# A change to a kernel

A Trainium2 kernel in raw Bass. Each change is traced through the code before it is run; then its result is given, and at the end why.

## The inputs

From the reference program:

~~~python
kernel_name = 'mk_adj_ffn_d2_adj_r2_b71f40'
~~~

The reference program's inputs, by name, type and shape:

~~~text
x: float32 [32, 256, 128]
adj: float32 [32, 256, 256]
L0_gnn_w_se: float32 [3, 128]
L0_gnn_b_se: float32 [3]
L0_gnn_conv1_w: float32 [128, 128, 1]
L0_gnn_bn1_g: float32 [128]
L0_gnn_bn1_b: float32 [128]
L0_gnn_bn1_m: float32 [128]
L0_gnn_bn1_v: float32 [128]
L0_gnn_conv2_w: float32 [128, 128, 17]
L0_gnn_bn2_g: float32 [128]
L0_gnn_bn2_b: float32 [128]
L0_gnn_bn2_m: float32 [128]
L0_gnn_bn2_v: float32 [128]
L0_gnn_w_msg: float32 [128, 128]
L0_gnn_b_msg: float32 [128]
L0_gnn_w_ih: float32 [384, 256]
L0_gnn_b_ih: float32 [384]
L0_gnn_w_hh: float32 [384, 128]
L0_gnn_b_hh: float32 [384]
L0_ffn_W_in: float32 [128, 644]
L0_ffn_conv_w: float32 [384, 4]
L0_ffn_conv_b: float32 [384]
L0_ffn_dt_bias: float32 [4]
L0_ffn_A_log: float32 [4]
L0_ffn_D: float32 [4]
L0_ffn_norm_w: float32 [256]
L0_ffn_W_out: float32 [256, 128]
L0_ffn_W_lin: float32 [128, 128]
L0_ffn_b_lin: float32 [128]
L1_gnn_weight: float32 [128, 128]
L1_gnn_bias: float32 [128]
L1_ffn_router_w: float32 [8, 128]
L1_ffn_w1: float32 [8, 341, 128]
L1_ffn_w2: float32 [8, 128, 341]
L1_ffn_w3: float32 [8, 341, 128]
~~~

## The kernel

This version passes the check below. Parts that the changes do not touch are left out, as marked.

~~~python
from contextlib import ExitStack
import concourse.bass as bass
from concourse import mybir
F32 = mybir.dt.float32
F32R = mybir.dt.float32r
ACT = mybir.ActivationFunctionType
ALU = mybir.AluOpType
AX = mybir.AxisListType
P = 128
BS = 32
N = 256
T = 4
G = 2
S = T * P
STEPS = BS * N // S
NT = STEPS * T
EPS = 1e-5
# ... lines 18 to 20 left out
    def back(self, lag):
        q = self.p - lag
        return Step(self.u + q // self.mod, q % self.mod, self.steps, self.mod)
    def live(self):
        return not isinstance(self.t, int) or 0 <= self.t < self.steps
def run_steps(eng, body, lags, steps=STEPS, mod=2):
    head = lags // mod + 1
    for t in range(mod * head):
        body(Step(t // mod, t % mod, steps, mod))
    with eng.Fori(head, steps // mod) as u:
        for p in range(mod):
            body(Step(u, p, steps, mod))
    for t in range(steps, steps + lags):
        body(Step(t // mod, t % mod, steps, mod))
def need(eng, sem, count):
    if isinstance(count, int) and count <= 0:
        return
    eng.wait_ge(sem, count)
def hold(eng, sem, count):
    need(eng, sem, count)
    if not isinstance(count, int):
        eng.nop(nofuse=True)
class Pair:
    def __init__(self, hi, lo):
        self.hi, self.lo = hi, lo
# ... lines 46 to 48 left out
    pe.matmul(out, lhsT.hi, rhs.hi, start=start, stop=False)
    pe.matmul(out, lhsT.hi, rhs.lo, start=False, stop=False)
    return pe.matmul(out, lhsT.lo, rhs.hi, start=False, stop=stop)
class Phase:
# ... lines 53 to 58 left out
    def sb(self, name, shape, dt=F32):
        return self.ctx.enter_context(self.nc.sbuf_tensor(self.name + name, shape, dt))
    def pair(self, name, shape):
        return Pair(self.sb(name + "_hi", shape, F32R), self.sb(name + "_lo", shape, F32R))
    def psum(self, name, shape):
        return self.ctx.enter_context(self.nc.psum_tensor(self.name + name, shape, F32))
    def sem(self, name):
        self.sems.append(self.nc.alloc_semaphore(name=self.name + name))
        return self.sems[-1]
def column(v):
    return v.rearrange("(p a) -> p a", a=1)
def spread(v, parts=P):
    return bass.AP(v.tensor, v.offset, [[0, parts]] + list(v.ap))
# ... lines 72 to 87 left out
def gnn_phase(nc, x_dram, adjT_dram, adj_dram, w, X, deg, eye):
    TAPS = 17
# ... lines 90 to 92 left out
    MS = M + EVEN - 1
# ... lines 94 to 97 left out
    with ExitStack() as ctx:
        ph = Phase(nc, ctx, "g_")
        sb, pair, sem = ph.sb, ph.pair, ph.sem
# ... lines 101 to 110 left out
        vecs = sb("vecs", [P, 14])
# ... lines 112 to 115 left out
        minus_half = sb("minus_half", [P, 4])
# ... lines 117 to 125 left out
        xs = pair("xs", [P, 2, S])
# ... lines 127 to 129 left out
        hs = pair("hs", [P, G, MS])
# ... lines 131 to 167 left out
        p_z = ph.psum("p_z", [P, S])
# ... lines 169 to 171 left out
        consts = sem("consts")
# ... lines 173 to 189 left out
        ghn_done, gh_ready, r_done, z_done, n_done = (sem(s) for s in ("ghn_done", "gh_ready", "r_done", "z_done", "n_done"))
        tr_ready, tz_ready, rg_ready, u_ready, tn_ready, d_ready, g_ready, hT_ready = (
            sem(s) for s in ("tr_ready", "tz_ready", "rg_ready", "u_ready", "tn_ready", "d_ready", "g_ready", "hT_ready"))
        back_done, x_updated = sem("back_done"), sem("x_updated")
        weights = [(w_lr, w["w_lr"]), (conv1, w["conv1T"]), (w_msg, w["w_msgT"]), (conv2, w["conv2T"]), (w_hh, w["w_hhT"]), (w_ih, w["w_ihT"])]
        FIRST, CONV2 = 3, 3
        stages = [sb(f"stage{k}", [P, dst.hi.shape[1]]) for k, (dst, _) in enumerate(weights)]
        w_in = [sem(f"w_in{k}") for k in range(len(weights))]
# ... lines 198 to 202 left out
            def body(s):
                if s.live():
                    hold(sp, mv_done, T * (s.t - 1))
                    sp.dma_start(X[:, bass.ts(s.t, T), :], x_dram[bass.ts(s.t, T)].rearrange("t p d -> p t d")).then_inc(x_in[s.p], 16)
                    hold(sp, masked, s.t - 1)
                    sp.dma_start(adjT[:, s.p], adjT_dram[bass.ts(s.t, G)].rearrange("g (a m) n -> m g a n", m=P)).then_inc(adj_in[s.p], 16)
                    hold(sp, deg_done, T * (s.t - 1))
                    sp.dma_start(adj[:, s.p], adj_dram[bass.ts(s.t, G)].rearrange("g (a n) m -> n (g a) m", n=P)).then_inc(rows_in[s.p], 16)
                if isinstance(s.t, int) and s.t == 0:
                    sp.dma_start(b_msg[:], spread(w["b_msg"])).then_inc(loaded, 16)
# ... lines 213 to 243 left out
            def body(s):
                a, b = s.back(1), s.back(2)
                if s.live():
                    layer_norm_rstd(pool, s, mv, veps, minus_half, rstd, mv_done, veps_done, rstd_done, xn_ready)
                if a.live():
                    need(pool, t1_ready, a.t + 1)
                    hold(pool, left_ready, a.t)
                    pool.tensor_scalar(t2[:], t1[:], lr_cols[:, 1:2], lr_cols[:, 2:3], ALU.mult, ALU.add).then_inc(t2_ready, 1)
                    pool.wait_ge(t2_ready, a.t + 1)
                    pool.tensor_tensor(q[:], t1[:], t2[:], ALU.mult).then_inc(q_ready, 1)
                    pool.wait_ge(h1_hi_f, 2 * (a.t + 1))
                    pool.tensor_tensor(hsf[:], h1f[:, 1, :, 0:MS], h1f[:, 0, :, 1:1 + MS], ALU.add).then_inc(hs_ready, 1)
                    pool.wait_ge(hs_hi, a.t + 1)
                    need(pool, conv2_done, 2 * a.t)
                    pool.tensor_tensor(hs.lo[:], hsf[:], hs.hi[:].bitcast(F32), ALU.subtract).then_inc(hs_split, 1)
                if b.live():
                    pool.wait_ge(tn_ready, b.t + 1)
                    need(pool, g_ready, b.t)
                    pool.tensor_tensor(xd[:], xf[:, b.p], tn[:], ALU.subtract).then_inc(d_ready, 1)
# ... lines 263 to 430 left out
        def _(pe):
            pe.wait_ge(w_split_first, FIRST)
            pe.wait_ge(bn_ready, 11)
            def body(s):
# ... lines 435 to 506 left out
            run_steps(pe, body, 2)
HEADS = 4
HD = 64
DI = HEADS * HD
# ... lines 511 to 524 stand in the diff
def dt_phase(nc, w, X, XT, table, deg, dinv, next_weights, cum_dram, eye):
    PAIR = 2 * T
    PAIRS = NT // PAIR
    COLS = NT * HEADS
    with ExitStack() as ctx:
        ph = Phase(nc, ctx, "t_")
        sb, sem = ph.sb, ph.sem
        w_dt = sb("w_dt", [P, HEADS])
        b_lin = sb("b_lin", [P, P])
        dt_bias, A_log, A_neg = (sb(s, [P, HEADS]) for s in ("dt_bias", "A_log", "A_neg"))
        upper, ones = sb("upper", [P, P]), sb("ones", [P, P])
        minus_half = sb("minus_half", [P, PAIR])
        eps = sb("eps", [P, 1])
# ... lines 538 to 542 left out
        cum, total = sb("cum", flat), sb("total", flat)
# ... lines 544 to 547 left out
        p_cum, p_total = ph.psum("p_cum", flat), ph.psum("p_total", flat)
# ... lines 549 to 553 left out
        def live(k):
            return 0 <= k < PAIRS
        @block.sync
        def _(sp):
# ... lines 558 to 564 left out
            rows = cum_dram.rearrange("h (c t p) -> c t h p", c=2, p=P)
# ... lines 566 to 571 left out
        def _(pool):
# ... lines 573 to 577 left out
            for k in range(PAIRS + 1):
# ... lines 579 to 585 left out
                if live(b):
# ... lines 587 to 589 left out
                    xt = X[:, b * PAIR:(b + 1) * PAIR, :]
                    pool.tensor_tensor(xt, xt, bb, ALU.add).then_inc(q["biased"], 1)
        @block.scalar
        def _(act):
            act.preload_act_table_set("natural_log_exp_and_others")
            act.wait_ge(q["consts"], 3)
            act.activation(logs[:], deg[:], ACT.Ln, bias=eps[:, 0:1]).then_inc(q["logs_done"], 1)
            act.wait_ge(q["logs_done"], 1)
            act.activation(rough[:], logs[:], ACT.Exp, scale=-0.5).then_inc(q["rough_done"], 1)
            act.wait_ge(q["loaded"], 16 * 5)
            act.activation(A_neg[:], A_log[:], ACT.Exp).then_inc(q["A_ready"], 1)
            for k in range(PAIRS):
                for h in range(2):
                    act.wait_ge(q["xT_done"], 2 * k + h + 1)
                    act.activation(XT[:, (2 * k + h) * S:(2 * k + h + 1) * S], p_xT[k % 2][:, h], ACT.Copy).then_inc(q["XT_ready"], 1)
            act.wait_ge(q["u_ready"], 1)
            act.activation(absu[:], u[:], ACT.Abs).then_inc(q["e_ready"], 1)
            act.wait_ge(q["e_ready"], 1)
            act.activation(e[:], absu[:], ACT.Exp, scale=-1.0).then_inc(q["e_ready"], 1)
# ... lines 609 to 615 stand in the diff
            act.activation(turned[:], p_turned[:], ACT.Copy).then_inc(q["turned_ready"], 1)
        @block.vector
        def _(dve):
            for k in range(PAIRS + 1):
                a = k - 1
                if live(k):
                    need(dve, q["rstd_done"], k - 1)
                    for j in range(PAIR):
                        dve.bn_stats(stats[:, k % 2, j, :], X[:, k * PAIR + j, :]).then_inc(q["stats_done"], 1)
# ... lines 625 to 627 left out
                if live(a):
                    need(dve, q["xT_done"], 2 * (a - 1))
                    dve.wait_ge(q["rstd_done"], a + 1)
                    for j in range(PAIR):
                        dve.tensor_scalar(xn[:, a % 2, j, :], X[:, a * PAIR + j, :], mv[:, a % 2, j, 0:1], rstd[:, a % 2, j:j + 1],
                                          ALU.subtract, ALU.mult).then_inc(q["xn_ready"], 1)
                if k == 2:
                    dve.wait_ge(q["rough_done"], 1)
                    dve.wait_ge(q["consts"], 3)
                    dve.scalar_tensor_tensor(out=vr[:], in0=deg[:], scalar=EPS, in1=rough[:], op0=ALU.add, op1=ALU.mult).then_inc(q["chain"], 1)
# ... lines 638 to 646 left out
            dve.tensor_tensor(u[:], p_dt[:], per_head(dt_bias[:]), ALU.add).then_inc(q["u_ready"], 1)
            dve.wait_ge(q["e_ready"], 3)
            dve.wait_ge(q["u_ready"], 1)
            dve.scalar_tensor_tensor(out=dt[:], in0=u[:], scalar=0.0, in1=l[:], op0=ALU.max, op1=ALU.add).then_inc(q["dt_ready"], 1)
            dve.wait_ge(q["dt_ready"], 1)
# ... lines 652 to 662 stand in the diff
                b = s - 1
                if s < STEPS:
                    k, h = divmod(s, 2)
                    pe.wait_ge(q["xn_ready"], T * (s + 1))
# ... lines 667 to 670 left out
                if b >= 0:
                    if b == 0:
                        pe.wait_ge(q["loaded"], 16 * 5)
                        pe.wait_ge(q["consts"], 3)
                    pe.wait_ge(q["XT_ready"], b + 1)
                    for j in range(T):
                        t = b * T + j
                        last = pe.matmul(p_dt[:, t], XT[:, t * P:(t + 1) * P], w_dt[:], start=True, stop=True)
                    last.then_inc(q["dt_done"], 1)
# ... lines 680 to 974 stand in the diff
TOPK = 2
H = 341
HP = H + 1
CH = [(0, P), (P, P), (2 * P, H - 2 * P)]
PASS = NT + EX
SLOTS = TOPK * PASS
REGION = PASS * P
# ... lines 982 to 985 left out
RES, XN, ROW = 0, P + 4, 2 * P + 4
# ... lines 987 to 989 left out
        return Pair(*(ctx.enter_context(nc.sbuf_tensor(f"{name}_{part}", shape, F32R)) for part in ("hi", "lo")))
    w2 = ctx.enter_context(nc.sbuf_tensor("w2", [P, len(CH), EX, P], F32))
    return pair("w1", [P, EX, HP]), pair("w3", [P, EX, HP]), w2
def dispatch_phase(nc, w, X, dinv, rows, source, words, pad_at, nothing, experts, adjT_dram, sorted_dram, eye):
    ADJ = 5
    XS, AGG, OUT = 1, 2, 3
# ... lines 996 to 999 left out
    PICK, DEST = TAKE, TAKE + 1
    SETS = STEPS + OUT
    KE = TOPK * EX
    END = STEPS + DEST + 1
    w1, w3, w2 = experts
    with ExitStack() as ctx:
        ph = Phase(nc, ctx, "c_")
        sb, sem = ph.sb, ph.sem
        weight, bias = sb("weight", [P, P]), sb("bias", [P, P])
        router, rev = sb("router", [P, EX]), sb("rev", [P, EX])
        before, ones = sb("before", [P, P]), sb("ones", [P, P])
# ... lines 1011 to 1020 left out
        scale, shift = sb("scale", [P, 2, 2, T]), sb("shift", [P, 2, 2, T])
        eps = sb("eps", [P, 1])
        xs = sb("xs", [P, 2, T, P])
# ... lines 1024 to 1050 left out
        weights = [(w["w1T"], w1), (w["w3T"], w3)]
        raw = [wk.lo[:, :, 0:H].bitcast(F32) for _, wk in weights]
        W_STEP = (4, 6)
        def live(s):
            return 0 <= s < STEPS
# ... lines 1056 to 1343 left out
        ph = Phase(nc, ctx, "e_")
        sb, pair, sem = ph.sb, ph.pair, ph.sem
        w1, w3, w2 = experts
        xg = sb("xg", [P, XG, ROW])
        xT = pair("xT", [P, D3, P])
# ... lines 1349 to 1358 left out
        def live(t):
            return 0 <= t < TICKS and t % (PASS + DRAIN) < PASS
# ... lines 1361 to 1475 left out
def build(nc, ins, out_dram, scratch):
    with ExitStack() as ctx:
        X = ctx.enter_context(nc.sbuf_tensor("x_tokens", [P, NT, P], F32))
        eye = ctx.enter_context(nc.sbuf_tensor("eye", [P, P], F32))
        deg, dinv = (ctx.enter_context(nc.sbuf_tensor(name, [P, NT], F32)) for name in ("deg", "dinv"))
        eye_in = ctx.enter_context(nc.semaphore("eye_in"))
        x_dram = ins["x"].rearrange("b (t p) d -> (b t) p d", p=P)
        with nc.Block() as block:
            @block.sync
            def _(sp):
                sp.dma_start(eye[:], ins["eye"]).then_inc(eye_in, 16)
                sp.wait_ge(eye_in, 16)
# ... lines 1488 to 1494 stand in the diff
        pad_at = ctx.enter_context(nc.sbuf_tensor("pad_at", [P, TOPK * EX], I32))
        nothing = ctx.enter_context(nc.sbuf_tensor("nothing", [P, ROW], F32))
        source = ctx.enter_context(nc.sbuf_tensor("source", [P, TOPK, PASS], I32))
        words = ctx.enter_context(nc.sbuf_tensor("words", [P, TOPK, PASS // QUAD], I32))
        rows = ctx.enter_context(nc.sbuf_tensor("rows", [P, NT, ROW], F32))
# ... lines 1500 to 1503 left out
def kernel(x, adj, L0_gnn_w_se, L0_gnn_b_se, L0_gnn_conv1_w, L0_gnn_bn1_g, L0_gnn_bn1_b, L0_gnn_bn1_m, L0_gnn_bn1_v,
# ... lines 1505 to 1511 left out
    def lay(a, *order):
        a = np.asarray(a)
        return np.ascontiguousarray(a.transpose(*order) if order else a)
    lr_const, w_lr = np.zeros((64, 4), np.float32), np.zeros((P, 64), np.float32)
    w_seT, b_se = np.asarray(L0_gnn_w_se).T, np.asarray(L0_gnn_b_se)
    for copy, (left_low, right_low) in enumerate(((0.0, 0.0), (0.0, -1.0), (-1.0, 0.0))):
        for base, low, forms in ((0, left_low, (("s", 0.0, 2.0), ("s", -1.0, 0.0), ("one", 0.0, -1.0))),
                                 (32, right_low, (("s", 0.0, 1.0), ("one", 0.0, 1.0), ("s", 1.0, 0.0)))):
            for form, (of, slope, offset) in enumerate(forms):
                rows = slice(base + 9 * copy + 3 * form, base + 9 * copy + 3 * form + 3)
                lr_const[rows] = np.stack([b_se if of == "s" else np.ones(3), *(np.full(3, v) for v in (slope, offset, low))], axis=1)
                w_lr[:, rows] = w_seT if of == "s" else 0.0
    arrays = {
# ... lines 1525 to 1534 left out
        "w1T": lay(L1_ffn_w1, 2, 0, 1).reshape(P, -1), "w3T": lay(L1_ffn_w3, 2, 0, 1).reshape(P, -1),
        "w2T": lay(L1_ffn_w2, 2, 0, 1).reshape(H, -1), "routerT": lay(L1_ffn_router_w, 1, 0),
        "rev8": np.arange(EX, 0, -1, dtype=np.float32), "before": np.triu(np.ones((P, P), np.float32), 1),
        "slot_no": np.arange(PASS, dtype=np.float32),
        "bases": np.tile(np.arange(EX, dtype=np.float32) * REGION, TOPK),
# ... lines 1540 to 1546 stand in the diff
        "mask": np.concatenate([np.triu(np.ones((P, P), np.float32)), np.ones((P, P), np.float32), np.triu(np.ones((P, P), np.float32))], axis=1),
    }
    nc = bacc.Bacc("TRN2", target_bir_lowering=False, num_devices=1)
    ins = {name: nc.dram_tensor(f"in_{name}", a.shape, F32, kind="ExternalInput").ap() for name, a in arrays.items()}
    out = nc.dram_tensor("out", (BS, N, P), F32, kind="ExternalOutput").ap()
    scratch = {"cum": nc.dram_tensor("cum_scratch", (HEADS, BS * N), F32, kind="Internal").ap(),
               "sorted0": nc.dram_tensor("sorted0_scratch", (ROWS, ROW), F32, kind="Internal").ap(),
               "sorted1": nc.dram_tensor("sorted1_scratch", (ROWS, ROW), F32, kind="Internal").ap()}
# ... lines 1555 to 1557 left out
~~~

## The check

Each version is built for the chip and then run in the instruction-level simulator with its race detector on. The run must end, and the outputs must be finite and agree with the reference within bounds. A version can fail by a data race, a semaphore race, a deadlock, NaN or inf, wrong values, a read of memory that it has not written, or a refusal by the build. The simulator fills memory that was never written with NaN and refuses most reads of bytes that still belong to an earlier tile.

## Change 1, to the kernel above

~~~diff
--- before.py
+++ after.py
@@ -511,14 +511,14 @@
 DS = 64
 XBC = DI + 2 * DS
 TAPS = 4
-HALF_DT, CUM, OFF = 0, 1, 2
+DT, NEG_CUM = 0, 1
 def mamba_weights(nc, ctx, w):
     shapes = {
         "w_in": ([P, DI + XBC], w["W_in_zx"]),
         "w_outT": ([P, DI], w["W_outT"]),
         "w_lin": ([P, P], w["W_lin"]),
         "vecs": ([P, 3 * TAPS + 3 + 2], w["mamba_vecs"]),
-        "half_D": ([P, HEADS], spread(w["D"])),
+        "D": ([P, 2], w["D"]),
         "mask": ([P, 3 * P], w["mask"]),
     }
     return {name: (ctx.enter_context(nc.sbuf_tensor("m_" + name, shape, F32)), src) for name, (shape, src) in shapes.items()}
@@ -609,7 +609,7 @@
             act.wait_ge(q["e_ready"], 2)
             act.activation(l[:], e[:], ACT.Ln, bias=1.0).then_inc(q["e_ready"], 1)
             act.wait_ge(q["dt_ready"], 1)
-            act.activation(table[:, :, HALF_DT], dt[:], ACT.Copy, scale=0.5).then_inc(q["table_ready"], 1)
+            act.activation(table[:, :, DT], dt[:], ACT.Copy).then_inc(q["table_ready"], 1)
             act.wait_ge(q["cum_done"], 2)
             act.activation(total[:], p_total[:], ACT.Copy).then_inc(q["total_ready"], 1)
             act.wait_ge(q["turned_done"], 1)
@@ -652,11 +652,11 @@
             dve.wait_ge(q["A_ready"], 2)
             dve.tensor_tensor(dA[:], dt[:], per_head(A_neg[:]), ALU.mult).then_inc(q["dA_ready"], 1)
             dve.wait_ge(q["cum_done"], 1)
-            dve.tensor_copy(cum[:], p_cum[:]).then_inc(q["cum_ready"], 1)
-            dve.tensor_copy(table[:, :, CUM], p_cum[:]).then_inc(q["table_ready"], 1)
+            dve.tensor_copy(cum[:, 0:NT:2], p_cum[:, 0:NT:2]).then_inc(q["cum_ready"], 1)
             dve.wait_ge(q["total_ready"], 1)
-            dve.wait_ge(q["cum_ready"], 1)
-            dve.tensor_tensor(table[:, :, OFF], total[:], cum[:], ALU.subtract).then_inc(q["table_ready"], 1)
+            dve.tensor_tensor(cum[:, 1:NT:2], p_cum[:, 1:NT:2], total[:, 0:NT:2], ALU.add).then_inc(q["cum_ready"], 1)
+            dve.wait_ge(q["cum_ready"], 2)
+            dve.tensor_scalar(table[:, :, NEG_CUM], cum[:], -1.0, None, ALU.mult).then_inc(q["table_ready"], 1)
         @block.tensor
         def _(pe):
             for s in range(STEPS + 1):
@@ -680,295 +680,224 @@
             pe.wait_ge(q["dA_ready"], 1)
             pe.matmul(p_cum[:], upper[:], dA[:], start=True, stop=True).then_inc(q["cum_done"], 1)
             pe.matmul(p_total[:], ones[:], dA[:], start=True, stop=True).then_inc(q["cum_done"], 1)
-            pe.wait_ge(q["cum_ready"], 1)
+            pe.wait_ge(q["cum_ready"], 2)
             for c in range(2):
                 half = cum[:, c * (NT // 2):(c + 1) * (NT // 2)].rearrange("p t h -> p (t h)")
                 last = pe.transpose(p_turned[:, c], half, eye[:])
             last.then_inc(q["turned_done"], 1)
 def mamba_phase(nc, weights, X, XT, table, cum_dram, eye):
-    CHUNKS = (1, 2, 0)
+    SILU, DEC, W_LAG, Y_LAG, GATED, OUT = 1, 1, 2, 2, 3, 4
     NB = 3 * P
+    BIG = 3.0e38
     with ExitStack() as ctx:
         ph = Phase(nc, ctx, "m_")
         sb, sem = ph.sb, ph.sem
-        w_in, w_outT, w_lin, vecs, half_D, mask = (weights[name][0] for name in ("w_in", "w_outT", "w_lin", "vecs", "half_D", "mask"))
+        w_in, w_outT, w_lin, vecs, D, mask = (weights[name][0] for name in ("w_in", "w_outT", "w_lin", "vecs", "D", "mask"))
         w_out = sb("w_out", [P, 2, P])
-        minus_half = sb("minus_half", [P, T])
-        xT = sb("xT", [P, 2, S])
+        minus_half, ones, eps = sb("minus_half", [P, T]), sb("ones", [P, 1]), sb("eps", [P, 1])
         cum = sb("cum", [P, 2, HEADS, S])
-        tab = sb("tab", [P, 2, T, 3, HEADS])
-        xp = sb("xp", [P, 3, G, TAPS - 1 + N])
         c_ = sb("c", [P, 2, 3, G, N])
-        xs = sb("xs", [P, 2, S])
-        BC = sb("BC", [P, 2, S])
-        Ct = sb("Ct", [DS, S])
-        xh = sb("xh", [P, T, DI])
+        xs = sb("xs", [P, 3, 2, S])
+        zs = sb("zs", [P, 4, 2, S])
+        Bt, Ct = sb("Bt", [DS, 2, S]), sb("Ct", [DS, 2, S])
         xdt = sb("xdt", [P, 2, T, DI])
-        xD = sb("xD", [P, 2, T, DI])
-        Gm = sb("Gm", [P, G, NB])
+        Gm = sb("Gm", [P, 2, G, NB])
         dec = sb("dec", [P, G, HEADS, NB])
         W = sb("W", [P, 2, G, HEADS, NB])
-        zz = sb("zz", [P, 2, T, DI])
-        y1 = sb("y1", [P, T, DI])
-        y2 = sb("y2", [P, 2, T, DI])
-        sq = sb("sq", [P, DI])
-        ss, ms, rs = sb("ss", [P, T]), sb("ms", [P, T]), sb("rs", [P, T])
-        half_rs = sb("half_rs", [P, 2, T])
-        yT = sb("yT", [P, 2, S])
-        p_x0 = ph.psum("p_x0", [P, S])
-        p_x12 = ph.psum("p_x12", [P, 2, S])
-        p_z = ph.psum("p_z", [P, T, DI])
-        p_xh = ph.psum("p_xh", [P, T, DI])
+        y1 = sb("y1", [P, 2, S])
+        y2 = sb("y2", [P, 2, 2, S])
+        sq = sb("sq", [P, 2, S])
+        ms, rs = sb("ms", [P, 2, T]), sb("rs", [P, 2, T])
+        p_x = ph.psum("p_x", [P, 3, S])
+        p_zY = ph.psum("p_zY", [P, 2, S])
+        p_hG = ph.psum("p_hG", [P, 2, S])
         p_o = ph.psum("p_o", [P, S])
-        p_yT = p_xh[:].rearrange("p t d -> p (t d)").rearrange("p (c n) -> p c n", c=2)
-        p_Y = p_x12[:].rearrange("p a b -> p (a b)").rearrange("p (t d) -> p t d", t=T)
-        p_G = (p_o[:, 0:NB], p_x0[:, 0:NB])
-        p_x = (p_x0[:], p_x12[:, 0, :], p_x12[:, 1, :])
-        names = ("Ct_ready consts w2_done w2_ready tab_ready x_done x_taken taps tanh_ready silu_ready z_done tz_ready "
-                 "zz_ready xh_done xh_ready xdt_ready xD_ready G_done Gm_ready diag_ready off_ready dec_ready W_ready Y_done "
-                 "y1_ready y2_ready ss_ready ms_ready rs_ready hrs_ready yT_done yT_ready out_done x_updated")
+        p_xh = p_hG[:].rearrange("p a b -> p (a b)").rearrange("p (t d) -> p t d", t=T)
+        p_ss = p_zY[:, 0, 0:T]
+        names = ("consts w2_done w2_ready x_done first_tap taps z_done zs_ready xs_ready B_ready C_ready xh_done xdt_ready G_done Gm_ready "
+                 "dec_ready W_ready Y_done y1_ready y2_ready sq_ready ss_done ms_ready rs_ready out_done x_updated")
         q = {s: sem(s) for s in names.split()}
-        xT_in, cum_in = ([sem(f"{name}_in{p}") for p in range(2)] for name in ("xT", "cum"))
+        cum_in = [sem(f"cum_in{p}") for p in range(2)]
         block = ctx.enter_context(nc.Block())
+        END = STEPS + OUT
+        def live(s):
+            return 0 <= s < STEPS
         @block.sync
         def _(sp):
-            def body(s):
-                if s.live():
-                    hold(sp, q["z_done"], s.t - 1)
-                    hold(sp, q["diag_ready"], 16 * (s.t - 1))
-                    hold(sp, q["off_ready"], 8 * (s.t - 1))
-                    sp.dma_start(xT[:, s.p], XT[:, bass.ts(s.t, S)]).then_inc(xT_in[s.p], 16)
-                    src = cum_dram[:, bass.ts(s.t, S)]
-                    sp.dma_start(cum[:, s.p], src.partition_broadcast(P)).then_inc(cum_in[s.p], 16)
-            run_steps(sp, body, 1)
+            for s in range(STEPS):
+                need(sp, q["dec_ready"], 16 * (s - 1))
+                sp.dma_start(cum[:, s % 2], cum_dram[:, s * S:(s + 1) * S].partition_broadcast(P)).then_inc(cum_in[s % 2], 16)
         @block.gpsimd
         def _(pool):
             pool.memset(minus_half[:], -0.5).then_inc(q["consts"], 1)
-            pool.memset(xp[:], 0.0).then_inc(q["consts"], 1)
-            pool.tensor_scalar(half_D[:], half_D[:], 0.5, None, ALU.mult).then_inc(q["consts"], 1)
+            pool.memset(ones[:], 1.0).then_inc(q["consts"], 1)
+            pool.memset(eps[:], EPS).then_inc(q["consts"], 1)
             pool.wait_ge(q["consts"], 3)
-            def body(s):
-                m, y = s.back(1), s.back(3)
-                if s.live():
-                    hold(pool, q["dec_ready"], s.t - 1)
-                    hold(pool, q["xdt_ready"], s.t - 1)
-                    pool.tensor_copy(tab[:, s.p], table[:, bass.ts(s.t, T)]).then_inc(q["tab_ready"], 1)
-                if y.live():
-                    need(pool, q["zz_ready"], y.t + 1)
-                    need(pool, q["yT_done"], y.t - 1)
-                    need(pool, q["y1_ready"], y.t + 1)
-                    pool.tensor_tensor(y2[:, y.p], y1[:], zz[:, y.p], ALU.mult).then_inc(q["y2_ready"], 1)
-                if m.live():
-                    need(pool, q["Y_done"], m.t - 1)
-                    need(pool, q["tab_ready"], m.t + 1)
-                    need(pool, q["xh_ready"], m.t + 1)
-                    xh4 = xh[:].rearrange("p t (h d) -> p t h d", h=HEADS)
-                    half_dt = tab[:, m.p, :, HALF_DT, :].rearrange("p t (h a) -> p t h a", a=1).broadcast_to([P, T, HEADS, HD])
-                    pool.tensor_tensor(xdt[:, m.p].rearrange("p t (h d) -> p t h d", h=HEADS), xh4, half_dt, ALU.mult).then_inc(q["xdt_ready"], 1)
-                    need(pool, q["y1_ready"], m.t - 1)
-                    for j in range(T):
-                        hD = half_D[:].rearrange("p (h a) -> p h a", a=1).broadcast_to([P, HEADS, HD])
-                        pool.tensor_tensor(xD[:, m.p, j].rearrange("p (h d) -> p h d", h=HEADS), xh4[:, j], hD, ALU.mult).then_inc(q["xD_ready"], 1)
-                    need(pool, q["dec_ready"], m.t + 1)
-                    need(pool, q["Gm_ready"], 2 * (m.t + 1))
-                    g1 = Gm[:, 1].rearrange("p (a n) -> p a n", a=1).broadcast_to([P, HEADS, NB])
-                    pool.tensor_tensor(W[:, m.p, 1], dec[:, 1], g1, ALU.mult).then_inc(q["W_ready"], 1)
-                if y.live():
-                    need(pool, q["rs_ready"], y.t)
-                    hold(pool, q["ss_ready"], T * (y.t + 1))
-                    pool.tensor_scalar(ms[:], ss[:], 1.0 / (4 * DI), EPS, ALU.mult, ALU.add).then_inc(q["ms_ready"], 1)
-                    need(pool, q["hrs_ready"], y.t)
-                    need(pool, q["ms_ready"], y.t + 1)
-                    pool.tensor_tensor(rs[:], ms[:], minus_half[:], ALU.pow).then_inc(q["rs_ready"], 1)
-                    need(pool, q["x_updated"], T * (y.t - 1))
-                    hold(pool, q["rs_ready"], y.t + 1)
-                    pool.tensor_scalar(half_rs[:, y.p], rs[:], 0.5, None, ALU.mult).then_inc(q["hrs_ready"], 1)
-            run_steps(pool, body, 3)
+            for s in range(STEPS):
+                need(pool, q["x_updated"], T * (s - 1))
+                pool.wait_ge(q["ms_ready"], s + 1)
+                pool.tensor_tensor(rs[:, s % 2], ms[:, s % 2], minus_half[:], ALU.pow).then_inc(q["rs_ready"], 1)
         @block.scalar
         def _(act):
-            act.preload_act_table(ACT.Exp)
+            act.preload_act_table(ACT.Silu)
             act.wait_ge(q["consts"], 3)
             act.wait_ge(q["w2_done"], 1)
             for k in range(2):
-                act.activation(w_out[:, k, :], p_z[:, k, 0:P], ACT.Copy, scale=vecs[:, 15 + k:16 + k]).then_inc(q["w2_ready"], 1)
-            def body(s):
-                m, y, o = s.back(1), s.back(3), s.back(4)
-                if o.live():
-                    need(act, q["out_done"], o.t)
-                    need(act, q["yT_done"], o.t + 1)
-                    act.activation(yT[:], p_yT, ACT.Copy).then_inc(q["yT_ready"], 1)
-                if m.live():
-                    need(act, q["G_done"], m.t)
-                    need(act, q["silu_ready"], 2 * m.t + 1)
-                    act.activation(Ct[:], BC[DS:P, m.p, :], ACT.Copy).then_inc(q["Ct_ready"], 1)
-                if s.live():
-                    need(act, q["silu_ready"], 2 * (s.t - 1))
-                    need(act, q["taps"], 9 * s.t)
-                    for i, k in enumerate(CHUNKS):
-                        act.wait_ge(q["x_done"], 3 * s.t + i + 1)
-                        px = p_x[k].rearrange("p (g n) -> p g n", g=G)
-                        act.activation(xp[:, k, :, TAPS - 1:], px, ACT.Copy).then_inc(q["x_taken"], 1)
+                act.activation(w_out[:, k, :], p_zY[:, k, 0:P], ACT.Copy, scale=vecs[:, 15 + k:16 + k]).then_inc(q["w2_ready"], 1)
+            for i in range(END):
+                s, d, y, o = i, i - DEC, i - GATED, i - OUT
+                if live(d):
+                    cc = c_[:, d % 2].rearrange("p k g n -> p k (g n)")
+                    act.wait_ge(q["taps"], 9 * (d + 1))
+                    need(act, q["y1_ready"], 2 * (d - 2))
+                    need(act, q["xh_done"], d - 2)
+                    act.activation(xs[:, d % 3], cc[:, 0:2], ACT.Silu).then_inc(q["xs_ready"], 1)
+                    need(act, q["G_done"], d - 1)
+                    act.activation(Bt[:, d % 2], cc[0:DS, 2], ACT.Silu).then_inc(q["B_ready"], 1)
+                    act.activation(Ct[:, d % 2], cc[DS:P, 2], ACT.Silu).then_inc(q["C_ready"], 1)
+                if live(s):
+                    need(act, q["C_ready"], s - 1)
+                    for k in range(3):
+                        act.wait_ge(q["x_done"], 3 * s + k + 1)
                         last_tap = k * TAPS + TAPS - 1
-                        act.activation(c_[:, s.p, k], px, ACT.Identity, scale=vecs[:, last_tap:last_tap + 1],
-                                       bias=vecs[:, 3 * TAPS + k:3 * TAPS + k + 1]).then_inc(q["x_taken"], 1)
-                if m.live():
-                    act.wait_ge(cum_in[m.p], 16 * (m.u + 1))
-                    need(act, q["W_ready"], 2 * m.t)
-                    act.wait_ge(q["tab_ready"], m.t + 1)
+                        act.activation(c_[:, s % 2, k], p_x[:, k].rearrange("p (g n) -> p g n", g=G), ACT.Identity, scale=vecs[:, last_tap:last_tap + 1],
+                                       bias=vecs[:, 3 * TAPS + k:3 * TAPS + k + 1]).then_inc(q["first_tap"], 1)
+                    act.wait_ge(q["z_done"], s + 1)
+                    need(act, q["y2_ready"], s - 3)
+                    act.activation(zs[:, s % 4], p_zY[:], ACT.Silu).then_inc(q["zs_ready"], 1)
+                if live(o):
+                    act.wait_ge(q["ss_done"], o + 1)
+                    need(act, q["rs_ready"], o - 1)
+                    act.activation(ms[:, o % 2], p_ss, ACT.Identity, scale=1.0 / DI, bias=eps[:, 0:1]).then_inc(q["ms_ready"], 1)
+                if live(d):
+                    act.wait_ge(cum_in[d % 2], 16 * (d // 2 + 1))
+                    need(act, q["W_ready"], 2 * d)
                     for g in range(G):
                         for h in range(HEADS):
-                            act.activation(dec[:, g, h, P:2 * P], cum[:, m.p, h, g * N + P:(g + 1) * N], ACT.Exp,
-                                           bias=tab[:, m.p, 2 * g, OFF, h:h + 1]).then_inc(q["off_ready"], 1)
-                    act.wait_ge(q["diag_ready"], 16 * (m.t + 1))
-                    diag = dec[:].rearrange("p g h (b n) -> p (g h) b n", b=3)[:, :, 0:3:2, :]
-                    act.activation(diag, diag, ACT.Exp).then_inc(q["dec_ready"], 1)
-                    need(act, q["z_done"], m.t + 1)
-                    need(act, q["y2_ready"], m.t - 1)
-                    act.activation(zz[:, m.p], p_z[:], ACT.Tanh, scale=0.5).then_inc(q["tz_ready"], 1)
-                    need(act, q["xdt_ready"], m.t)
-                    need(act, q["xD_ready"], T * m.t)
-                    need(act, q["xh_done"], m.t + 1)
-                    act.activation(xh[:], p_xh[:], ACT.Copy).then_inc(q["xh_ready"], 1)
-                if y.live():
-                    need(act, q["ms_ready"], y.t)
-                    need(act, q["y2_ready"], y.t + 1)
-                    for j in range(T):
-                        need(act, q["ss_ready"], T * y.t + j)
-                        act.activation(sq[:], y2[:, y.p, j], ACT.Square, accum_out=ss[:, j:j + 1]).then_inc(q["ss_ready"], 1)
-                if s.live():
-                    need(act, q["xh_done"], s.t)
-                    need(act, q["G_done"], s.t - 1)
-                    act.wait_ge(q["taps"], 9 * (s.t + 1))
-                    cc = c_[:, s.p].rearrange("p k g n -> p k (g n)")
-                    act.activation(BC[:, s.p], cc[:, 2], ACT.Tanh, scale=0.5).then_inc(q["tanh_ready"], 1)
-                    act.activation(xs[:], cc[:, 0:2], ACT.Tanh, scale=0.5).then_inc(q["tanh_ready"], 1)
-            run_steps(act, body, 4)
+                            for lo, hi, b in ((0, N, 0), (N, NB, 1)):
+                                l0 = g * N + b * P
+                                act.activation(dec[:, g, h, lo:hi], cum[:, d % 2, h, l0:l0 + hi - lo], ACT.Exp,
+                                               bias=table[:, d * T + 2 * g + b, NEG_CUM, h:h + 1]).then_inc(q["dec_ready"], 1)
+                if live(y):
+                    need(act, q["ss_done"], y)
+                    act.wait_ge(q["y2_ready"], y + 1)
+                    act.activation(sq[:], y2[:, y % 2], ACT.Square).then_inc(q["sq_ready"], 1)
         @block.vector
         def _(dve):
-            dve.wait_ge(q["consts"], 3)
-            def body(s):
-                m, v, o = s.back(1), s.back(2), s.back(4)
-                if m.live():
-                    dve.wait_ge(cum_in[m.p], 16 * (m.u + 1))
-                    need(dve, q["W_ready"], 2 * m.t)
-                    dve.wait_ge(q["tab_ready"], m.t + 1)
+            for i in range(END):
+                s, d, v, y, o = i, i - DEC, i - W_LAG, i - GATED, i - OUT
+                if live(y):
+                    dve.wait_ge(q["Y_done"], y + 1)
+                    dve.wait_ge(q["xs_ready"], y + 1)
+                    need(dve, q["y2_ready"], y)
+                    for k in range(2):
+                        dve.scalar_tensor_tensor(out=y1[:, k], in0=xs[:, y % 3, k], scalar=D[:, k:k + 1], in1=p_zY[:, k], op0=ALU.mult, op1=ALU.add).then_inc(q["y1_ready"], 1)
+                if live(v):
+                    dve.wait_ge(q["dec_ready"], 16 * (v + 1))
+                    dve.wait_ge(q["Gm_ready"], 2 * (v + 1))
+                    need(dve, q["Y_done"], v - 1)
                     for g in range(G):
-                        for b in range(2):
-                            for h in range(HEADS):
-                                l0 = g * N + b * P
-                                dve.tensor_scalar(dec[:, g, h, 2 * b * P:(2 * b + 1) * P], cum[:, m.p, h, l0:l0 + P],
-                                                  tab[:, m.p, 2 * g + b, CUM, h:h + 1], 0.0, ALU.subtract, ALU.min).then_inc(q["diag_ready"], 1)
-                if o.live():
-                    need(dve, q["hrs_ready"], o.t + 1)
-                    dve.wait_ge(q["out_done"], o.t + 1)
-                    for j in range(T):
-                        xt = X[:, o.t * T + j, :]
-                        dve.scalar_tensor_tensor(out=xt, in0=p_o[:, j * P:(j + 1) * P], scalar=half_rs[:, o.p, j:j + 1], in1=xt,
+                        gm = Gm[:, v % 2, g].rearrange("p (a n) -> p a n", a=1).broadcast_to([P, HEADS, NB])
+                        dve.scalar_tensor_tensor(out=W[:, v % 2, g], in0=dec[:, g], scalar=BIG, in1=gm, op0=ALU.min, op1=ALU.mult).then_inc(q["W_ready"], 1)
+                if live(y):
+                    dve.wait_ge(q["y1_ready"], 2 * (y + 1))
+                    dve.wait_ge(q["zs_ready"], y + 1)
+                    need(dve, q["out_done"], y - 1)
+                    need(dve, q["sq_ready"], y - 1)
+                    dve.tensor_tensor(y2[:, y % 2], y1[:], zs[:, y % 4], ALU.mult).then_inc(q["y2_ready"], 1)
+                if live(d):
+                    dve.wait_ge(q["xh_done"], d + 1)
+                    need(dve, q["Y_done"], d - 1)
+                    dt = table[:, d * T:(d + 1) * T, DT].rearrange("p t (h a) -> p t h a", a=1).broadcast_to([P, T, HEADS, HD])
+                    dve.tensor_tensor(xdt[:, d % 2].rearrange("p t (h e) -> p t h e", h=HEADS), p_xh.rearrange("p t (h e) -> p t h e", h=HEADS), dt, ALU.mult).then_inc(q["xdt_ready"], 1)
+                if live(s):
+                    for tap in range(TAPS - 1):
+                        shift = TAPS - 1 - tap
+                        for k in range(3):
+                            if tap == 0:
+                                dve.wait_ge(q["first_tap"], 3 * s + k + 1)
+                            else:
+                                dve.wait_ge(q["taps"], 9 * s + 3 * (tap - 1) + k + 1)
+                            out = c_[:, s % 2, k, :, shift:]
+                            x = p_x[:, k].rearrange("p (g n) -> p g n", g=G)[:, :, 0:N - shift]
+                            dve.scalar_tensor_tensor(out=out, in0=x, scalar=vecs[:, k * TAPS + tap:k * TAPS + tap + 1], in1=out, op0=ALU.mult, op1=ALU.add).then_inc(q["taps"], 1)
+                if live(d):
+                    dve.wait_ge(q["G_done"], d + 1)
+                    need(dve, q["W_ready"], 2 * (d - 1))
+                    for g in range(G):
+                        dve.tensor_tensor(Gm[:, d % 2, g], p_hG[:, g, 0:NB], mask[:], ALU.mult).then_inc(q["Gm_ready"], 1)
+                if live(o):
+                    dve.wait_ge(q["rs_ready"], o + 1)
+                    dve.wait_ge(q["out_done"], o + 1)
+                    for j in range(T):
+                        xt = X[:, o * T + j, :]
+                        dve.scalar_tensor_tensor(out=xt, in0=p_o[:, j * P:(j + 1) * P], scalar=rs[:, o % 2, j:j + 1], in1=xt,
                                                  op0=ALU.mult, op1=ALU.add).then_inc(q["x_updated"], 1)
-                if s.live():
-                    for n, tap in enumerate(range(TAPS - 1)):
-                        for i, k in enumerate(CHUNKS):
-                            if n == 0:
-                                dve.wait_ge(q["x_taken"], 6 * s.t + 2 * (i + 1))
-                            else:
-                                dve.wait_ge(q["taps"], 9 * s.t + 3 * (n - 1) + i + 1)
-                            dve.scalar_tensor_tensor(out=c_[:, s.p, k], in0=xp[:, k, :, tap:tap + N], scalar=vecs[:, k * TAPS + tap:k * TAPS + tap + 1],
-                                                     in1=c_[:, s.p, k], op0=ALU.mult, op1=ALU.add).then_inc(q["taps"], 1)
-                if m.live():
-                    dve.wait_ge(q["tz_ready"], m.t + 1)
-                    dve.scalar_tensor_tensor(out=zz[:, m.p].rearrange("p t d -> p (t d)"), in0=zz[:, m.p].rearrange("p t d -> p (t d)"), scalar=1.0,
-                                             in1=p_z[:].rearrange("p t d -> p (t d)"), op0=ALU.add, op1=ALU.mult).then_inc(q["zz_ready"], 1)
-                    need(dve, q["W_ready"], 2 * m.t)
-                    dve.wait_ge(q["G_done"], m.t + 1)
-                    for g in range(G):
-                        dve.scalar_tensor_tensor(out=Gm[:, g], in0=p_G[g], scalar=0.25, in1=mask[:], op0=ALU.mult, op1=ALU.mult).then_inc(q["Gm_ready"], 1)
-                    dve.wait_ge(q["dec_ready"], m.t + 1)
-                    need(dve, q["Y_done"], m.t - 1)
-                    dve.wait_ge(q["Gm_ready"], 2 * m.t + 1)
-                    g0 = Gm[:, 0].rearrange("p (a n) -> p a n", a=1).broadcast_to([P, HEADS, NB])
-                    dve.tensor_tensor(W[:, m.p, 0], dec[:, 0], g0, ALU.mult).then_inc(q["W_ready"], 1)
-                if v.live():
-                    need(dve, q["xD_ready"], T * (v.t + 1))
-                    need(dve, q["y2_ready"], v.t)
-                    need(dve, q["Y_done"], v.t + 1)
-                    dve.tensor_tensor(y1[:], p_Y, xD[:, v.p], ALU.add).then_inc(q["y1_ready"], 1)
-                if s.live():
-                    cc = c_[:, s.p].rearrange("p k g n -> p k (g n)")
-                    for k, (v_, c) in enumerate(((BC[:, s.p], cc[:, 2]), (xs[:], cc[:, 0:2]))):
-                        dve.wait_ge(q["tanh_ready"], 2 * s.t + k + 1)
-                        dve.scalar_tensor_tensor(out=v_, in0=v_, scalar=1.0, in1=c, op0=ALU.add, op1=ALU.mult).then_inc(q["silu_ready"], 1)
-            run_steps(dve, body, 4)
         @block.tensor
         def _(pe):
             for k in range(2):
-                last = pe.matmul(p_z[:, k, 0:P], w_outT[:, k * P:(k + 1) * P], w_lin[:], start=True, stop=True)
+                last = pe.matmul(p_zY[:, k, 0:P], w_outT[:, k * P:(k + 1) * P], w_lin[:], start=True, stop=True)
             last.then_inc(q["w2_done"], 1)
             pe.wait_ge(q["w2_ready"], 2)
-            def body(s):
-                m, v, o = s.back(1), s.back(2), s.back(4)
-                if o.live():
-                    if v.live():
-                        need(pe, q["xh_ready"], o.t + 3)
-                    need(pe, q["yT_ready"], o.t)
-                    need(pe, q["y2_ready"], o.t + 1)
+            pe.wait_ge(q["consts"], 3)
+            for i in range(END):
+                s, d, v, o = i, i - DEC, i - Y_LAG, i - OUT
+                if live(s):
+                    xT = XT[:, s * S:(s + 1) * S]
+                    need(pe, q["taps"], 9 * s)
+                    need(pe, q["first_tap"], 3 * s)
+                    for k in range(3):
+                        pe.matmul(p_x[:, k], w_in[:, DI + k * P:DI + (k + 1) * P], xT, start=True, stop=True).then_inc(q["x_done"], 1)
+                    need(pe, q["zs_ready"], s)
+                    need(pe, q["y1_ready"], 2 * (s - 2))
                     for k in range(2):
-                        for j in range(T):
-                            last = pe.transpose(p_yT[:, k, j * P:(j + 1) * P], y2[:, o.p, j, k * P:(k + 1) * P], eye[:])
-                    last.then_inc(q["yT_done"], 1)
-                if m.live():
-                    need(pe, q["zz_ready"], m.t)
-                    for j in range(T):
-                        last = pe.matmul(p_z[:, j, :], xT[:, m.p, j * P:(j + 1) * P], w_in[:, 0:DI], start=True, stop=True)
+                        last = pe.matmul(p_zY[:, k], w_in[:, k * P:(k + 1) * P], xT, start=True, stop=True)
                     last.then_inc(q["z_done"], 1)
-                if o.live():
-                    if v.live():
-                        need(pe, q["Gm_ready"], 2 * (o.t + 3))
-                    if not m.live():
-                        need(pe, q["x_updated"], T * o.t)
-                    pe.wait_ge(q["yT_ready"], o.t + 1)
+                if live(d):
+                    need(pe, q["Gm_ready"], 2 * d)
+                    pe.wait_ge(q["xs_ready"], d + 1)
                     for j in range(T):
                         for k in range(2):
-                            last = pe.matmul(p_o[:, j * P:(j + 1) * P], yT[:, k, j * P:(j + 1) * P], w_out[:, k, :], start=k == 0, stop=k == 1)
+                            last = pe.transpose(p_xh[:, j, k * P:(k + 1) * P], xs[:, d % 3, k, j * P:(j + 1) * P], eye[:])
+                    last.then_inc(q["xh_done"], 1)
+                if live(o):
+                    need(pe, q["x_updated"], T * o)
+                    pe.wait_ge(q["y2_ready"], o + 1)
+                    for j in range(T):
+                        for k in range(2):
+                            last = pe.matmul(p_o[:, j * P:(j + 1) * P], y2[:, o % 2, k, j * P:(j + 1) * P], w_out[:, k, :], start=k == 0, stop=k == 1)
                     last.then_inc(q["out_done"], 1)
-                if s.live():
-                    need(pe, q["Gm_ready"], 2 * (s.t - 1))
-                    need(pe, q["y1_ready"], s.t - 2)
-                    need(pe, q["x_taken"], 6 * s.t)
-                    pe.wait_ge(xT_in[s.p], 16 * (s.u + 1))
-                    for k in CHUNKS:
-                        pe.matmul(p_x[k], w_in[:, DI + k * P:DI + (k + 1) * P], xT[:, s.p], start=True, stop=True).then_inc(q["x_done"], 1)
-                if m.live():
-                    need(pe, q["yT_ready"], m.t - 2)
-                    pe.wait_ge(q["silu_ready"], 2 * (m.t + 1))
+                    pe.wait_ge(q["zs_ready"], min(s + 1, STEPS))
+                    need(pe, q["y1_ready"], 2 * min(s - 2, STEPS))
+                    pe.wait_ge(q["sq_ready"], o + 1)
                     for j in range(T):
                         for k in range(2):
-                            last = pe.transpose(p_xh[:, j, k * P:(k + 1) * P], xs[:, k, j * P:(j + 1) * P], eye[:])
-                    last.then_inc(q["xh_done"], 1)
-                if v.live():
-                    if s.live():
-                        pe.wait_ge(q["x_taken"], 6 * s.t + 4)
-                    need(pe, q["y1_ready"], v.t)
-                    pe.wait_ge(q["W_ready"], 2 * (v.t + 1))
-                    pe.wait_ge(q["xdt_ready"], v.t + 1)
+                            last = pe.matmul(p_ss[:, j:j + 1], sq[:, k, j * P:(j + 1) * P], ones[:], start=k == 0, stop=k == 1)
+                    last.then_inc(q["ss_done"], 1)
+                if live(d):
+                    pe.wait_ge(q["xdt_ready"], d + 1)
+                    pe.wait_ge(q["B_ready"], d + 1)
+                    pe.wait_ge(q["C_ready"], d + 1)
+                    for g in range(G):
+                        l0 = g * N
+                        pe.matmul(p_hG[:, g, 0:N], Bt[:, d % 2, l0:l0 + P], Ct[:, d % 2, l0:l0 + N], start=True, stop=True)
+                        last = pe.matmul(p_hG[:, g, N:NB], Bt[:, d % 2, l0 + P:l0 + N], Ct[:, d % 2, l0 + P:l0 + N], start=True, stop=True)
+                    last.then_inc(q["G_done"], 1)
+                if live(v):
+                    pe.wait_ge(q["zs_ready"], min(s + 1, STEPS))
+                    need(pe, q["y1_ready"], 2 * (v - 0))
+                    if live(o):
+                        pe.wait_ge(q["ms_ready"], o + 1)
+                    pe.wait_ge(q["W_ready"], 2 * (v + 1))
+                    pe.wait_ge(q["xdt_ready"], v + 1)
                     for g in range(G):
                         for h in range(HEADS):
+                            k, p0 = h // 2, h % 2 * HD
                             hs = slice(h * HD, (h + 1) * HD)
-                            Wh = W[:, v.p, g, h]
-                            pe.matmul(p_Y[:, 2 * g, hs], Wh[:, 0:P], xdt[:, v.p, 2 * g, hs], start=True, stop=True)
-                            pe.matmul(p_Y[:, 2 * g + 1, hs], Wh[:, P:2 * P], xdt[:, v.p, 2 * g, hs], start=True, stop=False)
-                            last = pe.matmul(p_Y[:, 2 * g + 1, hs], Wh[:, 2 * P:NB], xdt[:, v.p, 2 * g + 1, hs], start=False, stop=True)
+                            l0 = g * N
+                            pe.matmul(p_zY[p0:p0 + HD, k, l0:l0 + N], xdt[:, v % 2, 2 * g, hs], W[:, v % 2, g, h, 0:N], start=True, stop=False)
+                            last = pe.matmul(p_zY[p0:p0 + HD, k, l0 + P:l0 + N], xdt[:, v % 2, 2 * g + 1, hs], W[:, v % 2, g, h, N:NB], start=False, stop=True)
                     last.then_inc(q["Y_done"], 1)
-                if m.live():
-                    need(pe, q["x_updated"], T * (m.t - 2))
-                    need(pe, q["Ct_ready"], m.t + 1)
-                    if s.live():
-                        pe.wait_ge(q["x_taken"], 6 * (s.t + 1))
-                    for g in range(G):
-                        l0 = g * N
-                        pe.matmul(p_G[g][:, 0:N], BC[0:DS, m.p, l0:l0 + P], Ct[:, l0:l0 + N], start=True, stop=True)
-                        last = pe.matmul(p_G[g][:, N:NB], BC[0:DS, m.p, l0 + P:l0 + N], Ct[:, l0 + P:l0 + N], start=True, stop=True)
-                    last.then_inc(q["G_done"], 1)
-            run_steps(pe, body, 4)
 BF16 = mybir.dt.bfloat16
 I32 = mybir.dt.int32
 EX = 8
@@ -1488,7 +1417,7 @@
         gnn_phase(nc, x_dram, ins["adjT"], ins["adj"], ins, X, deg, eye)
         with ExitStack() as table_ctx:
             XT = table_ctx.enter_context(nc.sbuf_tensor("xT_all", [P, NT * P], F32))
-            table = table_ctx.enter_context(nc.sbuf_tensor("table", [P, NT, 3, HEADS], F32))
+            table = table_ctx.enter_context(nc.sbuf_tensor("table", [P, NT, 2, HEADS], F32))
             weights = mamba_weights(nc, table_ctx, ins)
             dt_phase(nc, ins, X, XT, table, deg, dinv, weights, scratch["cum"], eye)
             mamba_phase(nc, weights, X, XT, table, scratch["cum"], eye)
@@ -1540,7 +1469,7 @@
         "restart": np.tile(np.array([0.0] + [1.0] * 8, np.float32), TOPK * EX),
         "gcn_w": lay(L1_gnn_weight), "gcn_b": lay(L1_gnn_bias),
         "W_in_zx": lay(np.asarray(L0_ffn_W_in)[:, :DI + XBC]), "W_dt": lay(np.asarray(L0_ffn_W_in)[:, DI + XBC:]),
-        "dt_bias": lay(L0_ffn_dt_bias), "A_log": lay(L0_ffn_A_log), "D": lay(L0_ffn_D), "b_lin": lay(L0_ffn_b_lin),
+        "dt_bias": lay(L0_ffn_dt_bias), "A_log": lay(L0_ffn_A_log), "D": lay(np.repeat(np.asarray(L0_ffn_D), HD).reshape(2, P), 1, 0), "b_lin": lay(L0_ffn_b_lin),
         "W_outT": lay(L0_ffn_W_out, 1, 0), "W_lin": lay(L0_ffn_W_lin),
         "mamba_vecs": np.concatenate([np.asarray(L0_ffn_conv_w).reshape(3, P, TAPS).transpose(1, 0, 2).reshape(P, -1),
                                       np.asarray(L0_ffn_conv_b).reshape(3, P).T, np.asarray(L0_ffn_norm_w).reshape(2, P).T], axis=1),
~~~

### Trace

1. The diff, hunk by hunk.
   - Table constants: `HALF_DT, CUM, OFF` become `DT, NEG_CUM`; the weight `half_D` [P,4] becomes `D` [P,2].
   - dt_phase ACT: `table[:, :, DT]` is an unscaled copy.
   - dt_phase DVE: `cum` is written in even and odd tiles; `NEG_CUM` replaces two table writes. PE now waits `cum_ready` 2.
   - mamba_phase is rewritten: unrolled loops, Silu instead of Tanh, transposed Y, banks `p_x` 3, `p_zY` 2, `p_hG` 2, `p_o` 1, sum of squares by matmul into `p_ss`.
   - `table` becomes [P, NT, 2, HEADS]; host `D` is repeated per channel and transposed.

2. dt_phase. STEPS is 8192/512 = 16 and NT is 64. Even tiles come from `p_cum` after `cum_done` 1. Odd tiles add `total[:, 0:NT:2]` after `total_ready` 1, which ACT raises after `cum_done` 2. Both raise `cum_ready`, so `pe.wait_ge(q["cum_ready"], 2)` and DVE's own wait cover all of `cum`. A sequence is two tiles, so odd tile plus previous total is the running sum over 256 tokens. `table_ready` now totals 2 instead of 3; no printed line waits for it, and lines 558 to 589 are only partly printed. The table is read in the next Block.

3. Does the space fit? The old mamba buffers sum to 136744 bytes per partition. The new: w_out and constants 1048, cum 16384, c 12288, xs 12288, zs 16384, Bt and Ct 8192, xdt 8192, Gm 6144, dec 12288, W 24576, y1 4096, y2 8192, sq 4096, ms and rs 64, giving 134232. The table loses 1024 and D loses 8 bytes. This is less than the passing version. PSUM: 3+2+2+1 = 8 banks, exactly the eight the Trainium skill's PSUM page gives.

4. `p_zY` carries z(s), ss(o), Y(v) in turn within iteration i.
   - At i=6, z(6) waits `zs_ready` 6 and `y1_ready` 8. Y(3), written at i=5, is read by the y1 pair that raises the count from 6 to 8. Closed.
   - ss(2) waits `zs_ready` 7, so z(6) has been read. Y(4) waits `ms_ready` 3, so ss(2) has been read, and `y1_ready` 8.
   - At i=18 no Y is live, so does ss at i=19 overwrite unread sums? At i=19, o=15: `need(pe, q["x_updated"], T * o)` is 60, which needs the update of step 14, hence `rs_ready` 15, hence `ms_ready` 15. Closed.

5. Accumulation bits in `p_zY`. For g=0, h=0: start over columns 0:256 on partitions 0:64, then an accumulate on 128:256. h=1 lands on partitions 64:128, other quadrants. g=1 starts again in the same bank and clears the bits, but g=0's group is finished and the PSUM page says data is kept. `p_ss` columns are closed in turn as well. The two `p_hG[:, g]` matmuls are each single.

6. The other banks.
   - `p_hG`: transposes wait `Gm_ready` 2d; G waits `xdt_ready` d+1, after DVE read `p_xh`.
   - `p_x`: matmuls wait `taps` 9s and `first_tap` 3s; DVE tap 0 on chunk k waits `first_tap` 3s+k+1, so ACT and DVE are in different banks.
   - `p_o`: waits `x_updated` T*o. Closed.

7. SBUF slots.
   - `xs[d % 3]`: rewritten after `y1_ready` 2(d-2), which is step d-3, and `xh_done` d-2. Exact.
   - `zs[s % 4]`: `y2_ready` s-3, step s-4. Exact.
   - `c_[s % 2]`: `C_ready` s-1 covers step s-2; the xs and B reads precede it on ACT, a strict FIFO by the Trainium skill.
   - Gm: `W_ready` 2(d-1). W and xdt: `Y_done` minus one. dec: `W_ready` 2d. y2: both `out_done` y-1 and `sq_ready` y-1. sq: `ss_done` y. ms: `rs_ready` o-1; rs: `x_updated` T(s-1).
   - cum: `dec_ready` 16(s-1), with 2*4*2 = 16 increments per step. All close.

8. Is there a cycle at a middle trip, i=6? PE needs y1(3) from DVE before z(6); DVE's first work is y1(3), needing Y(3) from i=5. ACT's xs(5) needs taps(5) from DVE i=5. DVE W(4) needs dec(4) from ACT i=5, y2(3) needs zs(3) and old counts, xdt(5) needs xh(5), which PE issues after z(6). Taps(6) need `first_tap`, which needs x(6). Gm(5) needs G(5), which follows ss(2); ss(2) needs zs(6) and sq(2), the latter from ACT i=5. ACT ms(2) needs ss(2), then dec(5) needs W(4), done. The update of step 2 needs rs(2) from pool, which needs ms(2). No cycle. At i=0..3 the `need` counts at or below zero vanish; at i=16..19 the `min(..., STEPS)` caps hold.

9. The mathematics. Tap shift 3-tap adds x[l-shift] per sequence through the [G, N-shift] view, equal to the zero-padded form. W is indexed [s, l]: bias `NEG_CUM` per partition s, `cum` along l, mask triu, ones, triu. Y[d, l] = sum of xdt[s, d] W[s, l]. Channel k*128+p belongs to head 2k + p//64, matching `p0 = h % 2 * HD` and `np.repeat(D, HD).reshape(2, P)` transposed. ms is ss/256 + EPS, and the factors 0.5 and 0.25 leave together with Tanh.

10. Operand rules. Every DVE instruction has at most one PSUM input: y1 takes `p_zY`, taps `p_x`, Gm and xdt `p_hG`, the update `p_o`. Pool touches only ms, rs and minus_half. PE reads `ones` after `consts` 3, ACT reads `eps` after the same wait. Silu is a listed activation function; its set differs from Exp's possibly, which costs time only, since the build loads the set.

11. Does the unclamped Exp give inf? For l < s, `cum[l] - cum[s]` is positive, and 128 tokens of dt*|A| can pass 88, so `dec` may hold +inf. The values drawn are not printed. `scalar=BIG, op0=ALU.min` turns inf into 3.0e38 before the multiply, and 3.0e38 times the mask's 0 is 0, so no NaN reaches W. Only a check on intermediate inf would catch this; the stated condition is finite outputs. For l >= s the exponent is not positive.

12. Weighing. No ordering, slot or count fault was found. The riskiest new access is `p_ss` inside `p_zY`, closed by `ms_ready` o+1 before Y and by `x_updated` at the tail. What remains is a possible inf in `dec` and the unseen use of `table_ready`. The forecast is a pass, with inf on the way as the leading alternative.

Verdict before the run: it passes the check (chance of passing: 74 in 100).

### Result

The version produced NaN or inf.

~~~text
NonfiniteError: dt.float32@m_cum_set:[[4096, 128], [1, 256]]_acted has 8128 nonfinite elements, 24.8046875%
~~~

## Trying a fix

Step 11 found it: the ACT `Exp` reading `m_cum` (row 4096) for columns `0:N` is itself checked, before `BIG` acts. The 8128 elements are 128*127/2, every l < s. The exponent must be clamped at 0 before `Exp`, and `Relu` on ACT can do it.

~~~diff
--- before.py
+++ after.py
@@ -512,5 +512,5 @@
 XBC = DI + 2 * DS
 TAPS = 4
-DT, NEG_CUM = 0, 1
+DT, CUM = 0, 1
 def mamba_weights(nc, ctx, w):
     shapes = {
@@ -657,5 +657,5 @@
             dve.tensor_tensor(cum[:, 1:NT:2], p_cum[:, 1:NT:2], total[:, 0:NT:2], ALU.add).then_inc(q["cum_ready"], 1)
             dve.wait_ge(q["cum_ready"], 2)
-            dve.tensor_scalar(table[:, :, NEG_CUM], cum[:], -1.0, None, ALU.mult).then_inc(q["table_ready"], 1)
+            dve.tensor_copy(table[:, :, CUM], cum[:]).then_inc(q["table_ready"], 1)
         @block.tensor
         def _(pe):
@@ -716,5 +716,5 @@
         p_ss = p_zY[:, 0, 0:T]
         names = ("consts w2_done w2_ready x_done first_tap taps z_done zs_ready xs_ready B_ready C_ready xh_done xdt_ready G_done Gm_ready "
-                 "dec_ready W_ready Y_done y1_ready y2_ready sq_ready ss_done ms_ready rs_ready out_done x_updated")
+                 "gap_ready dec_ready W_ready Y_done y1_ready y2_ready sq_ready ss_done ms_ready rs_ready out_done x_updated")
         q = {s: sem(s) for s in names.split()}
         cum_in = [sem(f"cum_in{p}") for p in range(2)]
@@ -726,5 +726,5 @@
         def _(sp):
             for s in range(STEPS):
-                need(sp, q["dec_ready"], 16 * (s - 1))
+                need(sp, q["gap_ready"], 16 * (s - 1))
                 sp.dma_start(cum[:, s % 2], cum_dram[:, s * S:(s + 1) * S].partition_broadcast(P)).then_inc(cum_in[s % 2], 16)
         @block.gpsimd
@@ -777,6 +777,9 @@
                             for lo, hi, b in ((0, N, 0), (N, NB, 1)):
                                 l0 = g * N + b * P
-                                act.activation(dec[:, g, h, lo:hi], cum[:, d % 2, h, l0:l0 + hi - lo], ACT.Exp,
-                                               bias=table[:, d * T + 2 * g + b, NEG_CUM, h:h + 1]).then_inc(q["dec_ready"], 1)
+                                act.activation(dec[:, g, h, lo:hi], cum[:, d % 2, h, l0:l0 + hi - lo], ACT.Relu, scale=-1.0,
+                                               bias=table[:, d * T + 2 * g + b, CUM, h:h + 1]).then_inc(q["gap_ready"], 1)
+                    act.wait_ge(q["gap_ready"], 16 * (d + 1))
+                    flat_dec = dec[:].rearrange("p g h n -> p (g h n)")
+                    act.activation(flat_dec, flat_dec, ACT.Exp, scale=-1.0).then_inc(q["dec_ready"], 1)
                 if live(y):
                     need(act, q["ss_done"], y)
@@ -794,5 +797,5 @@
                         dve.scalar_tensor_tensor(out=y1[:, k], in0=xs[:, y % 3, k], scalar=D[:, k:k + 1], in1=p_zY[:, k], op0=ALU.mult, op1=ALU.add).then_inc(q["y1_ready"], 1)
                 if live(v):
-                    dve.wait_ge(q["dec_ready"], 16 * (v + 1))
+                    dve.wait_ge(q["dec_ready"], v + 1)
                     dve.wait_ge(q["Gm_ready"], 2 * (v + 1))
                     need(dve, q["Y_done"], v - 1)
~~~

`Relu` of `CUM` at s minus `cum` at l is never negative, so `Exp` with scale -1.0 stays at or below 1, and l >= s keeps its value. ACT waits for all 16 `gap_ready` increments before the in-place `Exp`; SP follows `gap_ready`, and DVE waits for `dec_ready` at v + 1. No buffer is added and no wait crosses engines anew. The run stopped early, so a later race or value fault may still be hidden. Chance of passing: 82 in 100.

The patched version passed the check.

The pass confirms that clamping the exponent at 0 before `Exp` removes the fault, and this check met no later fault; the patched version was not run on a chip. The patch removes the inf itself, which the check rejects, though on a chip the outputs would likely have been the same without it. It gives up the direct `Exp` into `dec` and the `NEG_CUM` table, and clamps the off-diagonal block needlessly. The min with `BIG` now does nothing. DVE could clamp instead, as the removed lines did.

## Why change 1 failed

The rule comes from the check's list of failures: "NaN or inf" stands apart from its condition on the outputs, so an activation's own result can count; the message bears this out, since it names the result of an activation that reads `m_cum`. Before the change, `ALU.subtract, ALU.min` against 0.0 came ahead of the diagonal `Exp`.

On a chip, likely only the checker objects: inf would become 3.0e38, and the mask's 0 makes it 0. That was not run.

The trace in hindsight. Step 11 went wrong in its closing, not its mechanism. It saw that "`dec` may hold +inf" and then wrote "Only a check on intermediate inf would catch this; the stated condition is finite outputs." The first half is true; the second half is the false step, since it reads the check's condition as if inf between instructions were allowed. Step 12 then ranked it as a mere alternative.

The printed code pointed the other way: the removed lines clamped before `Exp`, and the new `BIG = 3.0e38` has a use only if `dec` reaches inf.

The byte sums of step 3 (136744 and 134232), the semaphore counts of steps 4 and 7 and the bank arguments hold, and the patched version passed with the banks and slots as they were. Step 10's "Pool touches only ms, rs and minus_half" is not exact: `pool.memset` also writes `ones` and `eps`; both are in SBUF, so nothing follows from the slip.

To carry over. When a change moves a clamp from before an `Exp` to after it, check the sign of the exponent over the masked region: under a check that rejects a nonfinite activation result, a later `min` and a zero mask do not excuse an inf.
